# A change to a kernel

A Trainium2 kernel in raw Bass. Each change is traced through the code before it is run; then its result is given, and at the end why.

## The inputs

From the reference program:

~~~python
kernel_name = 'mk_adaln_attn_ffn_d1_seqx_r4_091a1c'
~~~

The reference program's inputs, by name, type and shape:

~~~text
x: float32 [32, 64, 1024]
itok_B_8_3872: int32 [32]
itok_B_0_15: int32 [32]
L0_cond_log_dt: float32 [64]
L0_cond_C: float32 [64, 64, 2]
L0_cond_log_A_real: float32 [64, 64]
L0_cond_A_imag: float32 [64, 64]
L0_cond_D: float32 [64]
L0_attn_Wq: float32 [1024, 1024]
L0_attn_Wk: float32 [256, 1024]
L0_attn_Wv: float32 [256, 1024]
L0_attn_Wo: float32 [1024, 1024]
L0_cond2_weights: float32 [16, 64, 64]
L0_ffn_W_base: float32 [1024, 1024]
L0_ffn_gate_W: float32 [8, 1024]
L0_ffn_A: float32 [8, 8, 1024]
L0_ffn_B: float32 [8, 1024, 8]
~~~

## The kernel

This version passes the check below. Parts that the changes do not touch are left out, as marked.

~~~python
from contextlib import ExitStack
import concourse.bass as bass
import numpy as np
from concourse import mybir
F32 = mybir.dt.float32
F32R = mybir.dt.float32r
I32 = mybir.dt.int32
U32 = mybir.dt.uint32
ALU = mybir.AluOpType
ACT = mybir.ActivationFunctionType
AX_X = mybir.AxisListType.X
P = 128
NB, S, L = 32, 64, 1024
TOK = NB * S
NJ = L // P
NMODE = 64
HD, NKV, REP = 32, 8, 4
# ... lines 18 to 21 left out
NPROJ = NE + NE * RANK
NBASE = NPROJ + L
# ... lines 24 to 26 left out
HB = 32
HGRP = 8
NHG = S // HGRP
HALF = P // 2
GP = HGRP // 2
KROW = P - 1 + L
ROUND = 12582912.0
# ... lines 34 to 48 left out
NCONST = _layout(("ident", P), ("cos", S), ("sin", S), ("causal", S), ("pos", NJ), ("step", HB),
                 ("off", 3), ("off_rad", 3), ("half_pi", 1), ("chan", 1), ("iota8", NE))
def constants():
# ... lines 52 to 56 left out
    put("ident", np.eye(P))
# ... lines 58 to 66 left out
    put("step", np.arange(HB)[None, :])
    im = (p >= NMODE)[:, None]
    off = np.concatenate([np.where(im, 0.5, 0.25), np.where(im, 0.25, 0.0), np.where(im, 0.0, 0.25)], axis=1)
    put("off", off)
    put("off_rad", off * SIN_SCALE)
# ... lines 72 to 75 left out
def across(ap, n):
    return ap.unsqueeze(1).to_broadcast([ap.shape[0], n, ap.shape[1]])
def along(ap, n):
    return ap.unsqueeze(2).to_broadcast([ap.shape[0], ap.shape[1], n])
def build(nc, x_conv, x_nat, lens, cond, modes, d_skip,
          w_qk, w_v, w_o, w_cond, w_ffn, w_b, consts, out):
    ctx = ExitStack()
    with ctx:
        def sb(name, shape, dt=F32, stack=ctx):
            return stack.enter_context(nc.sbuf_tensor(name, shape, dt))
        def signal(name):
            return ctx.enter_context(nc.semaphore(name))
        def signals(name, ring):
            return [signal(f"{name}{i}") for i in range(ring)]
        kpad = nc.dram_tensor("kpad", [S, KROW + 1], F32, kind="Internal")
# ... lines 91 to 93 left out
        x1_dram = nc.dram_tensor("x1_scratch", [TOK, L], F32, kind="Internal").ap()
        ps = ctx.enter_context(nc.psum_tensor("ps", [P, 8, 512], F32))
        cst = sb("cst", [P, NCONST])
        def C(name):
            at, n = CONSTS[name]
            return cst[:, at:at + n]
        s12 = ExitStack()
        y = [sb(f"y_{n}", [P, NJ, NB, S], F32R, s12) for n in ("hi", "lo")]
        WR = 3
        W_FIRST = 6
        wraw = sb("wraw", [P, WR, NJ * P], F32, s12)
        wsp = [sb(f"w12_{n}", [P, WR, NJ * P], F32R, s12) for n in ("hi", "lo")]
        s1 = ExitStack()
        TR = 3
        toep = sb("toep", [P, TR, L + HALF], F32, s1)
        XH, XR = 2, 2
        xc = sb("xc", [P, XR, 2, XH, NJ * NB], F32, s1)
# ... lines 111 to 116 left out
        d_at = sb("d_at", [P, NHG, 2], F32, s1)
        zeros = ym[0:S, 0, 0, 0:P - 1]
        GC = HGRP * HB
        ph = sb("ph", [P, 2, GC], F32, s1)
        mg = sb("mg", [P, 2, GC], F32, s1)
        rn = sb("rn", [P, 3, GC], F32, s1)
        ltab, rtab = ph[:, 0, :], ph[:, 1, :]
        ksb = sb("ksb", [P, 2, 2, GP * HB], F32, s1)
        s1.close()
        s2 = ExitStack()
        RR = 2
        rot = sb("rot", [P, RR, 512], F32, s2)
        rc = sb("rc", [P, RR, 512], F32, s2)
        SR = 3
        rf = sb("rf", [P, SR, 512], F32, s2)
        q_0 = sb("q_0", [P, 2, NQT, S], F32, s2)
        kc = sb("kc", [P, 2, NG, P], F32, s2)
        VR = 4
        vc = sb("vc", [P, VR, 4, 4, HD], F32, s2)
        CR = 3
        sc = sb("sc", [P, CR, 1024], F32, s2)
        stat = sb("stat", [P, CR, 3, 16], F32, s2)
        causal = sb("causal", [P, REP, S], F32, s2)
# ... lines 140 to 145 stand in the diff
            n = upto - sum(used.get(stack, []))
            take(stack, name, [P, n])
        def take(stack, name, shape, dt=F32):
            used.setdefault(stack, []).append(int(np.prod(shape[1:])))
            return sb(name, shape, dt, stack)
        Y_END = 2 * NJ * NB * S
        W_PART = WR * NJ * P
        ROPE_AT = Y_END + 3 * W_PART
        Q_AT = ROPE_AT + (2 * RR + SR) * 512
        QTOK = TOK // 4
        y_cols = [p[:].rearrange("p j b s -> p j (b s)") for p in y]
        def wo(part, t):
            return y_cols[part][:, 2 * (t % 4):2 * (t % 4) + 2, t // 4 * QTOK:(t // 4 + 1) * QTOK]
        over = ExitStack()
        take(over, "y_hi_again", [P, Y_END // 2])
# ... lines 161 to 164 left out
        def ot(part, i):
            return y_cols[part][:, 2 * (i % 2):2 * (i % 2) + 2, 2 * QTOK:3 * QTOK]
        s3 = ExitStack()
        def spare(name, part, j, shape):
            fill(s3, f"before_{name}", (part * NJ + j) * 4 * QTOK + 2 * QTOK)
            return take(s3, name, shape)
        xr = [spare(f"xr_{n}", 0, 4 + n, [P, L]) for n in range(3)]
        craw = spare("craw", 0, 7, [P, NPAIR, S])
        pr = spare("pr", 1, 4, [P, 2, 512])
        x1_first = spare("x1_0", 1, 5, [P, L])
# ... lines 175 to 183 left out
        x1_late = [take(s4, f"x1_{n}", [P, L]) for n in (2, 3)]
# ... lines 185 to 189 left out
        bexp_hi = take(s4, "bexp_hi", [2 * NH, L], F32R)
        bexp_lo = take(s4, "bexp_lo", [2 * NH, L], F32R)
        bexp_raw = take(s4, "bexp_raw", [2 * NH, L])
# ... lines 193 to 201 left out
        x1 = [x1_first, take(s4, "x1_1", [P, L])] + x1_late
# ... lines 203 to 213 left out
        s5.close()
        ld_cst, ld_prm, ld_len, ld_d = signal("ld_cst"), signal("ld_prm"), signal("ld_len"), signal("ld_d")
        ld_cond, ld_cmix = signal("ld_cond"), signal("ld_cmix")
        st_zero, st_first, st_k = signal("st_zero"), signals("st_first", GP), signals("st_k", 2 * XH)
        ld_near, ld_mid = signal("ld_near"), signal("ld_mid")
        ld_toep, ld_xc = signals("ld_toep", TR), signals("ld_xc", XR)
        ld_w = signals("ld_w", WR)
        st_stg = signals("st_stg", SR)
        ld_w3, ld_q, ld_k = signals("ld_w3", NQT), signals("ld_q", 2), signals("ld_k", 2)
        ld_v, ld_x = signals("ld_v", VR), signals("ld_x", 3)
        st_x1, st_last = signals("st_x1", 3), signal("st_last")
        ld_w4, ld_p4 = signals("ld_w4", NJ), signal("ld_p4")
        ld_x1, st_out = signals("ld_x1", 4), signals("st_out", 4)
        a_set, v_set, v_rho, v_ang, v_cs = [signal(n) for n in (
            "a_set", "v_set", "v_rho", "v_ang", "v_cs")]
# ... lines 229 to 234 stand in the diff
            "pe_k", "v_kl", "v_ke", "v_k")]
        pe_conv, v_mask, a_yhi, g_ylo = [signal(n) for n in (
            "pe_conv", "v_mask", "a_yhi", "g_ylo")]
        a_whi, g_wlo, pe_unit = [signal(n) for n in (
            "a_whi", "g_wlo", "pe_unit")]
        pe_v, v_v = signal("pe_v"), signal("v_v")
        pe_m, v_rot, v_rcos, g_rsin, g_rsum = [signal(n) for n in (
            "pe_m", "v_rot", "v_rcos", "g_rsin", "g_rsum")]
        a_w3, v_w3, g_w3 = [signal(n) for n in (
            "a_w3", "v_w3", "g_w3")]
        pe_s, v_sc, v_max, g_sub, a_exp, v_sum, v_rec, g_prob = [signal(n) for n in (
            "pe_s", "v_sc", "v_max", "g_sub", "a_exp", "v_sum", "v_rec", "g_prob")]
        v_pt, pe_o, a_othi, v_otlo, pe_y, a_pr, g_x1 = [signal(n) for n in (
            "v_pt", "pe_o", "a_othi", "v_otlo", "pe_y", "a_pr", "g_x1")]
        a_p4, g_p4, a_w4, v_w4 = [signal(n) for n in (
            "a_p4", "g_p4", "a_w4", "v_w4")]
        pe_mix, a_xfhi, v_xflo = [signal(n) for n in (
            "pe_mix", "a_xfhi", "v_xflo")]
        pe_f, v_gate, a_gate, v_h, pe_ht, a_hthi, v_htlo, pe_out, v_out = [signal(n) for n in (
            "pe_f", "v_gate", "a_gate", "v_h", "pe_ht", "a_hthi", "v_htlo", "pe_out", "v_out")]
        v_causal = signal("v_causal")
        v_wts, v_base = signal("v_wts"), signal("v_base")
        def bank(n):
            return ps[:, n, :]
# ... lines 259 to 261 left out
        def M(name):
            return t64[:, names64.index(name), :]
        LOGDT, LOGA, AIM, CRE, CIM = (prm[:, i, :] for i in range(5))
        def load_parameters(sp):
            for half in (slice(0, NMODE), slice(NMODE, P)):
                sp.dma_start(prm[half, :, :], modes).then_inc(ld_prm, 16)
            sp.dma_start(cst[:], consts).then_inc(ld_cst, 16)
            sp.wait_ge(g_zero, 2)
            sp.dma_start(kpad.ap()[:, 0:P - 1], zeros).then_inc(st_zero, 16)
            skip = d_skip.rearrange("(a g u k) -> k a g u", a=1, u=2, k=GP)
            for k in range(GP):
                sp.dma_start(d_at[k * HB:k * HB + 1, :, :], skip[k], allow_slow_non_contiguous=True).then_inc(ld_d, 16)
            sp.dma_start(len_i[:], lens.partition_broadcast(P)).then_inc(ld_len, 16)
            load_x_conv(sp, 0)
        def decay_rates(act):
# ... lines 277 to 281 left out
            act.activation(M("tanh"), M("rho"), ACT.Tanh, scale=0.5).then_inc(a_set, 1)
            act.activation(M("den"), M("ar"), ACT.Square).then_inc(a_set, 1)
            act.activation(M("aim2"), AIM, ACT.Square).then_inc(a_set, 1)
        def magnitudes(act, g):
            for i in range(2):
                act.wait_ge(g_mag, 2 * g + i + 1)
                act.activation(mg[:, i, :], mg[:, i, :], ACT.Exp).then_inc(a_mag, 1)
        def step_of(g):
            return g + 1
        def step_heads(step):
            return slice(step * GP, (step + 1) * GP) if step < 2 else slice((step - 1) * HGRP, step * HGRP)
        def step_cols(step):
            return slice(step * P, (step + 1) * P) if step < 2 else slice(0, GC)
        def sines(act, step):
            act.wait_ge(v_round, 3 * (step + 1))
            part = step_cols(step)
            for i in range(3):
                act.activation(rn[:, i, part], rn[:, i, part], ACT.Sin, scale=-SIN_SCALE,
                                          bias=C("off_rad")[:, i:i + 1]).then_inc(a_sin, 1)
        def first_magnitudes_and_sines(act):
            magnitudes(act, 0)
            act.wait_ge(v_ang, 1)
            act.wait_ge(ld_cst, 16)
            act.activation(M("sh"), M("r"), ACT.Sin, scale=0.5).then_inc(a_set, 1)
            act.activation(M("ch"), M("r"), ACT.Sin, scale=0.4999998, bias=C("half_pi")).then_inc(a_set, 1)
# ... lines 307 to 312 stand in the diff
                gp.wait_ge(g_rtab, 2)
            hs = slice(g * HGRP, (g + 1) * HGRP)
            for i, r in enumerate(("rho32", "rho")):
                gp.tensor_tensor(mg[:, i, :].rearrange("p (h s) -> p h s", s=HB), along(M(r)[:, hs], HB),
                                            across(C("step"), HGRP), ALU.mult).then_inc(g_mag, 1)
        def first_exponents(gp):
            gp.memset(zeros, 0.0).then_inc(g_zero, 1)
            gp.memset(d_at[:], 0.0).then_inc(g_zero, 1)
            gp.wait_ge(ld_cst, 16)
# ... lines 322 to 332 stand in the diff
            gp.wait_ge(g_set, link.n)
        link.n = 0
        def first_factors(gp):
            gp.wait_ge(a_set, 6)
            gp.tensor_tensor(M("den"), M("den"), M("aim2"), ALU.add).then_inc(g_den, 1)
            gp.tensor_tensor(M("em"), M("e1"), M("tanh"), ALU.mult)
            gp.tensor_tensor(M("u"), AIM, CRE, ALU.mult)
            gp.tensor_tensor(M("ua"), M("ar"), CIM, ALU.mult)
            link(gp, gp.tensor_tensor(M("w"), AIM, CIM, ALU.mult))
            gp.tensor_tensor(M("em"), M("em"), M("tanh"), ALU.add)
            link(gp, gp.tensor_tensor(M("u"), M("u"), M("ua"), ALU.add))
            gp.tensor_tensor(M("tanh"), M("e1"), M("e1"), ALU.add)
            link(gp, gp.tensor_tensor(M("ua"), M("ar"), CRE, ALU.mult))
            link(gp, gp.tensor_tensor(M("w"), M("w"), M("ua"), ALU.subtract))
            gp.wait_ge(a_set, 9)
            gp.tensor_tensor(M("sh2"), M("sh2"), M("e1"), ALU.mult)
# ... lines 349 to 354 left out
            if chain.n > 0:
                v.wait_ge(v_set, chain.n)
        chain.n = 0
        def phase_rates(v):
            v.wait_ge(a_set, 2)
            chain(v, v.scalar_tensor_tensor(M("rho"), M("ar"), -1.0, M("dt"), ALU.mult, ALU.mult))
            v.tensor_scalar(M("rho32"), M("rho"), float(HB), None, ALU.mult).then_inc(v_rho, 1)
            chain(v, v.tensor_tensor(M("th"), AIM, M("dt"), ALU.mult))
            chain(v, v.tensor_scalar(M("k"), M("th"), 1.0 / TWO_PI, ROUND, ALU.mult, ALU.add))
            chain(v, v.tensor_scalar(M("k"), M("k"), ROUND, None, ALU.subtract))
            chain(v, v.scalar_tensor_tensor(M("t0"), M("k"), -PI_A, M("th"), ALU.mult, ALU.add))
            chain(v, v.scalar_tensor_tensor(M("t1"), M("k"), -PI_B, M("t0"), ALU.mult, ALU.add))
            chain(v, v.scalar_tensor_tensor(M("r"), M("k"), -PI_C, M("t1"), ALU.mult, ALU.add))
            chain(v, v.tensor_scalar(M("vr"), M("r"), 1.0 / TWO_PI, None, ALU.mult))
            chain(v, v.tensor_scalar(M("t0"), M("vr"), float(HB), ROUND, ALU.mult, ALU.add))
# ... lines 370 to 386 stand in the diff
        def phases(v, step):
            phase_turns(v, step)
            phase_fractions(v, step)
        def first_tables(v):
            v.wait_ge(ld_cst, 16)
            phases(v, 0)
            v.wait_ge(g_den, 1)
            chain(v, v.reciprocal(M("den"), M("den")))
            v.wait_ge(g_set, 4)
            v.scalar_tensor_tensor(M("u"), M("u"), 2.0, M("den"), ALU.mult, ALU.mult)
            chain(v, v.scalar_tensor_tensor(M("w"), M("w"), 2.0, M("den"), ALU.mult, ALU.mult))
            v.wait_ge(g_fac, 1)
            v.tensor_tensor(M("t0"), M("sh"), M("u"), ALU.mult)
            v.tensor_tensor(M("t1"), M("em"), M("w"), ALU.mult)
            v.tensor_tensor(M("th"), M("sh"), M("w"), ALU.mult)
            chain(v, v.tensor_tensor(M("k"), M("em"), M("u"), ALU.mult))
            v.tensor_tensor(M("cr"), M("t0"), M("t1"), ALU.add)
            chain(v, v.tensor_tensor(M("ci"), M("th"), M("k"), ALU.subtract))
        def tables(v, step):
            part, hs = step_cols(step), step_heads(step)
            for i, c in enumerate(("cr", "ci")):
                v.wait_ge(a_sin, 3 * step + i + 1)
                w = rn[:, i, part].rearrange("p (h s) -> p h s", s=HB)
                chain(v, v.tensor_tensor(w, w, along(M(c)[:, hs], HB), ALU.mult))
            chain(v, v.tensor_tensor(rn[:, 0, part], rn[:, 0, part], rn[:, 1, part], ALU.subtract))
            v.wait_ge(a_mag, 2 if step < 2 else 2 * step)
            if step >= 2:
                v.wait_ge(pe_k, step)
            v.tensor_tensor(ltab[:, part], rn[:, 0, part], mg[:, 0, part], ALU.mult).then_inc(v_tab, 1)
# ... lines 416 to 443 stand in the diff
                    rows = slice(r * HALF, (r + 1) * HALF)
                    mm = pe.matmul(ps[:, 6 + r, cols], ltab[rows, cols], rtab[rows, cols], start=True, stop=True)
            mm.then_inc(pe_k, 1)
        def stored_before(g):
            return 16 * 2 * ((g + 1) // 2)
        def kernels_out(v, g):
            v.wait_ge(pe_k, step_of(g) + 1)
            if g == 2:
                for pair in range(GP):
                    v.wait_ge(st_first[pair], 16 * 2)
            if g > 2:
                for pair in range(XH):
                    v.wait_ge(st_k[g % 2 * XH + pair], stored_before(g - 2))
            k = ksb[:, g % 2, :, :]
            low = ps[:, 6, 0:GC].rearrange("p (u b) -> p u b", u=2)
            high = ps[:, 7, 0:GC].rearrange("p (u b) -> p u b", u=2)
# ... lines 460 to 466 stand in the diff
            eng.wait_ge(v_k, step_of(g) + 1)
            heads = kpad.ap()[g * HGRP:(g + 1) * HGRP, P - 1:P - 1 + L].rearrange("(u k) (a b) -> k a u b", u=2, b=HB)
            for pair in range(XH):
                for k in (pair, XH + pair):
                    eng.dma_start(heads[k], ksb[k * HB:(k + 1) * HB, g % 2, :, k * HB:(k + 1) * HB])\
                       .then_inc(st_k[g % 2 * XH + pair], 16)
        def kernels_stored(eng, n):
            g = n // GP
            if g == 0:
                eng.wait_ge(st_first[n], 16 * 2)
            else:
                eng.wait_ge(st_k[g % 2 * XH + n % XH], stored_before(g))
        def head(n, r):
            return n // XH * 2 * XH + r * XH + n % XH
        def load_x_conv(sp, t):
            if t >= XR:
                sp.wait_ge(pe_conv, (t - XR + 1) * XH)
            halves = x_conv.rearrange("(c q) h n -> q c h n", c=2)
            for r in range(2):
                first = head(t * XH, r)
                sp.dma_start(xc[r * HALF:(r + 1) * HALF, t % XR, :, :, :], halves[:, :, first:first + XH, :]).then_inc(ld_xc[t % XR], 16)
        FIRST_ROWS = [(0, 2 * P + HALF), (2 * P + HALF, NJ // 2 * P + HALF), (NJ // 2 * P + HALF, L + HALF)]
        ROW_HALVES = [(0, (L + HALF) // 2), ((L + HALF) // 2, L + HALF)]
# ... lines 490 to 493 left out
        def load_rows(eng, n, r, lo, hi, landed):
            eng.dma_start(toep[r * HALF:(r + 1) * HALF, n % TR, lo:hi],
                          bass.AP(kpad, head(n, r) * (KROW + 1) + lo, [[1, HALF], [1, hi - lo]])).then_inc(landed, 16)
        def load_first_toeplitz(eng, r):
            eng.wait_ge(st_zero, 16)
            kernels_stored(eng, 0)
            for (lo, hi), landed in zip(FIRST_ROWS, (ld_near, ld_mid, ld_toep[0])):
                load_rows(eng, 0, r, lo, hi, landed)
        def load_second_toeplitz(eng):
            kernels_stored(eng, 1)
            for r in range(2):
                load_rows(eng, 1, r, 0, L + HALF, ld_toep[1])
        def load_toeplitz(sp, n):
            if n - TR + 1 > 0:
                sp.wait_ge(pe_conv, n - TR + 1)
            for r in range(2):
                for lo, hi in ROW_HALVES:
                    load_rows(sp, n, r, lo, hi, ld_toep[n % TR])
        W_PIECES = 4
        W_COLS = NJ * P // W_PIECES
# ... lines 514 to 522 stand in the diff
                    load_x_conv(sp, t)
                kernels_stored(sp, n)
                load_toeplitz(sp, n)
                part, piece = divmod(n - W_FIRST + 1, W_PIECES)
                if 0 <= part < 3:
                    cols = slice(piece * W_COLS, (piece + 1) * W_COLS)
                    source = w_v[:, part * NJ * P:(part + 1) * NJ * P] if part < 2 else w_qk[0]
                    sp.dma_start(wraw[:, part, cols], source[:, cols]).then_inc(ld_w[part // 2 * 2], 16)
        def wide(pe, n, c, d, start, stop=False):
            at = d * P + (1 - c) * HALF
            for r in range(2):
                rows = slice(r * HALF, (r + 1) * HALF)
                mm = pe.matmul(ps[:, 2 * (n % 3) + r, d * NB:NJ * NB], toep[rows, n % TR, at:at + P],
                               xc[rows, n // XH % XR, 1 - c, n % XH, 0:(NJ - d) * NB],
                               start=start, stop=stop)
            return mm
        def narrow(pe, n, c, d, start, stop=False):
            for half in range(2):
                at = d * P + (1 + half - c) * HALF
                for r in range(2):
                    rows = slice(r * HALF, (r + 1) * HALF)
                    mm = pe.matmul(ps[half * HALF:(half + 1) * HALF, 2 * (n % 3) + r, d * NB:NJ * NB], toep[rows, n % TR, at:at + HALF],
                                   xc[rows, n // XH % XR, 1 - c, n % XH, 0:(NJ - d) * NB],
# ... lines 546 to 549 left out
        def convolve(pe, n):
            t = n // XH
# ... lines 552 to 560 left out
                    if n == 0 and (d, c) == (2, 0):
                        pe.wait_ge(ld_mid, 16 * 2)
                    if n == 0 and (d, c) == (4, 0):
                        pe.wait_ge(ld_toep[0], 16 * 2)
                    mm = wide(pe, n, c, d, start=((d, c) == WIDE[0]))
                for d, c in NARROW:
                    mm = narrow(pe, n, c, d, start=False, stop=((d, c) == NARROW[-1]))
            else:
                for d, c in [WIDE[0]] + NARROW:
                    mm = narrow(pe, n, c, d, start=((d, c) == WIDE[0]))
                for d, c in WIDE[1:]:
                    if n == 1 and (d, c) == WIDE[5]:
                        kernels_pe(pe, 1)
                    mm = wide(pe, n, c, d, start=False, stop=((d, c) == WIDE[-1]))
            mm.then_inc(pe_conv, 1)
        def keep_busy(pe, times, n):
# ... lines 577 to 586 stand in the diff
            keep_busy(pe, 1, 2 * P)
            for n in range(S // 2):
                convolve(pe, n)
                if n % GP == 3 and n // GP + 2 < NHG:
# ... lines 591 to 598 stand in the diff
            v.tensor_copy(len_f[:], len_i[:]).then_inc(v_len, 1)
            v.wait_ge(v_len, 1)
            v.tensor_tensor(valid[:], across(len_f[:], NJ), along(C("pos"), NB), ALU.is_gt).then_inc(v_valid, 1)
            v.wait_ge(v_valid, 1)
            tables(v, 1)
# ... lines 604 to 609 stand in the diff
                    kernels_out(v, g + 1)
                if k == 2 and g + 2 < NHG:
                    tables(v, step_of(g + 2))
                v.wait_ge(pe_conv, n + 1)
                if n - 1 > 0:
                    v.wait_ge(a_yhi, n - 1)
                if n - 1 > 0:
                    v.wait_ge(g_ylo, n - 1)
                pair = ps[:, 2 * (n % 3):2 * (n % 3) + 2, 0:NJ * NB]
                v.tensor_tensor(ym[:, n % 2, :, :], pair,
                                across(valid[:].rearrange("p j b -> p (j b)"), 2), ALU.mult).then_inc(v_mask, 1)
                if n == 0:
                    kernels_out(v, 1)
                if k == 0 and g + 2 < NHG:
                    phases(v, step_of(g + 2))
        def y_pair(part, n, i):
            return y[part][:, :, :, head(n, i)]
# ... lines 627 to 632 stand in the diff
            magnitudes(act, 1)
            sines(act, step_of(1))
            for n in range(S // 2):
                g = n // GP
                if n % GP == 1 and g + 2 < NHG:
                    magnitudes(act, g + 2)
                    sines(act, step_of(g + 2))
                if n % GP == 0 and 0 < g < NHG - 1:
                    store_kernels(act, g + 1)
                if n == W_FIRST + 9:
                    weight_hi(act, -1)
                if n == W_FIRST + 13:
                    weight_hi(act, 0)
                act.wait_ge(v_mask, n + 1)
                act.activation(y_pair(0, n, 0), ym_pair(n, 0), ACT.Copy)
                act.activation(y_pair(0, n, 1), ym_pair(n, 1), ACT.Copy).then_inc(a_yhi, 1)
                if n == 0:
                    store_kernels(act, 1)
        def conv_lo(gp):
            exponents(gp, 1)
            for n in range(S // 2):
                g = n // GP
                if n % GP == 0 and g + 2 < NHG:
# ... lines 656 to 666 left out
        def w_slot(m):
            return slice(0, 2) if m < 0 else slice((m + 2) % WR, (m + 2) % WR + 1)
        def w_loaded(eng, m):
            s = w_slot(m).start
            pieces = (2 * W_PIECES, 0, W_PIECES)[s]
            whole = 0 if m <= 0 else (m - 1) // WR + 1 if s == 0 else m // WR + (s == 1)
            eng.wait_ge(ld_w[s], 16 * (pieces + whole))
        def w_users(m):
            return 0 if m <= 0 else 1 if m < WR else m - WR + 2
        def load_weights(sp, m):
# ... lines 677 to 681 left out
            sp.dma_start(wraw[:, s, :], w_qk[m]).then_inc(ld_w[s], 16)
        def weight_hi(act, m):
# ... lines 684 to 686 left out
            act.activation(wsp[0][:, w_slot(m), :], wraw[:, w_slot(m), :], ACT.Copy).then_inc(a_whi, 1)
        def value_weight_lo(gp, part):
            gp.wait_ge(a_whi, 1)
            return gp.tensor_tensor(wsp[1][:, part, :], wraw[:, part, :], wsp[0][:, part, :].bitcast(F32), ALU.subtract)
        def weight_lo(gp, m):
            gp.wait_ge(a_whi, m + 2)
            gp.tensor_tensor(wsp[1][:, w_slot(m), :], wraw[:, w_slot(m), :],
# ... lines 694 to 705 left out
        def tile_done(eng, n):
            m, g = ORDER[n]
            if g < 3:
                eng.wait_ge(pe_m, sum(other < 3 for _, other in ORDER[:n + 1]))
            else:
                eng.wait_ge(pe_unit, m + 2)
        def stores_up_to(n):
            return 16 * (n // SR + 1)
        def stored(eng, n):
            eng.wait_ge(st_stg[n % SR], stores_up_to(n))
        def qkv_transfers(sp):
# ... lines 717 to 722 left out
            for i, (m, g) in enumerate(ORDER):
                n = NVB + i
                if i % 4 == 0 and i // 4 + WR < NU:
                    load_weights(sp, i // 4 + WR)
# ... lines 727 to 746 left out
                sp.wait_ge(g_rsum, i + 1)
                src = rf[:, n % SR, :]
                if m < NG:
                    sp.dma_start(k_dram[m, :, g * 512:(g + 1) * 512], src).then_inc(st_stg[n % SR], 16)
                else:
                    sp.dma_start(q_dram[8 * g:8 * g + 8, :, m - NG, :].rearrange("b p s -> p b s"), src.rearrange("p (b s) -> p b s", s=S)).then_inc(st_stg[n % SR], 16)
                if (m, g) == (Z, 0):
                    for last in range(n - SR + 1, n + 1):
                        stored(sp, last)
                    load_q(sp, 0)
                    for t in range(4):
                        load_w3(sp, t)
                    load_q(sp, 1)
            for n in range(NVB + 4 * NU - SR, NVB + 4 * NU):
                stored(sp, n)
        def qkv_matmuls(pe):
            yt = [p.rearrange("p j b s -> p j (b s)") for p in (y[0][:], y[1][:])]
            wv = [w[:, 0:2, :].rearrange("p a n -> p (a n)").rearrange("p (j d) -> p j d", j=NJ) for w in wsp]
            pe.wait_ge(v_ke, NHG + 1)
            pe.wait_ge(a_whi, 1)
            pe.wait_ge(g_wlo, 1)
            def value_tile(h, b0, b1, s0, s1):
                out = ps[:, h, :].rearrange("p (b s) -> p b s", s=S)[:, 0:b1 - b0, s0:s1]
                out = out if b0 == 0 else bank(h + NG * (b0 // 8))
                for j in range(NJ):
                    for a, b in PASSES:
                        mm = pe.matmul(out, wv[a][:, j, h * P:(h + 1) * P], y[b][:, j, b0:b1, s0:s1],
                                       start=(j == 0 and a + b == 0), stop=(j == NJ - 1 and a == 1))
                return mm
            pe.wait_ge(v_mask, S // 2 - 1)
            pe.wait_ge(a_yhi, S // 4)
            pe.wait_ge(g_ylo, S // 4)
            for h in range(NG):
                value_tile(h, 0, 8, 0, S // 2)
            pe.wait_ge(v_mask, S // 2)
            pe.wait_ge(a_yhi, S // 2)
            pe.wait_ge(g_ylo, S // 2)
# ... lines 784 to 810 left out
        def v_ready(eng, n):
            if n < NVB - 1:
                eng.wait_ge(pe_v, n + 1)
            else:
                eng.wait_ge(pe_unit, 1)
        def staging_free(eng, n):
            if n >= SR:
                stored(eng, n - SR)
# ... lines 819 to 835 left out
        def qkv_rope(v):
            swap = [(i + HD // 2) % HD for i in range(HD)]
            v.wait_ge(g_ylo, S // 2)
            v.tensor_copy(causal[:], across(C("causal"), REP)).then_inc(v_causal, 1)
# ... lines 840 to 843 left out
            for n in range(4 * NU):
                m, g = ORDER[n]
                lead = n - LEAD
                if lead == 0:
                    v.wait_ge(v_causal, 1)
                    scale(v, 0)
                    maximum(v, 0)
                    wo_lo(v, 0)
                if lead == 1:
                    scale(v, 1)
                    maximum(v, 1)
                    sums(v, 0)
                if lead == 2:
                    scale(v, 2)
# ... lines 858 to 863 left out
                if lead == 4:
                    scale(v, 3)
# ... lines 866 to 873 left out
                if lead == 6:
                    scale(v, 4)
# ... lines 876 to 882 left out
                v.tensor_tensor(rc[:, n % RR, :].rearrange("p (b s) -> p b s", s=S),
                                            acc.rearrange("p (b s) -> p b s", s=S), across(C("cos"), 8), ALU.mult).then_inc(v_rcos, 1)
            wo_lo(v, 6)
        def qkv_rope_sin(gp):
            for n in range(4 * NU):
# ... lines 888 to 910 left out
                gp.tensor_tensor(r, r, across(C("sin"), 8), ALU.mult).then_inc(g_rsin, 1)
# ... lines 912 to 914 left out
                gp.tensor_tensor(rf[:, (NVB + n) % SR, :], rot[:, n % RR, :], rc[:, n % RR, :], ALU.add).then_inc(g_rsum, 1)
# ... lines 916 to 921 left out
        def wo_split(eng, t):
            eng.wait_ge(a_w3, t + 1)
            if sum(n not in WO_GP for n in range(t + 1)) > 0:
                eng.wait_ge(v_w3, sum(n not in WO_GP for n in range(t + 1)))
            if sum(n in WO_GP for n in range(t + 1)) > 0:
                eng.wait_ge(g_w3, sum(n in WO_GP for n in range(t + 1)))
        def wo_hi(act, t):
            act.wait_ge(ld_w3[t], 16)
            act.activation(wo(0, t), wo_raw(t), ACT.Copy).then_inc(a_w3, 1)
        def wo_lo(eng, t):
            eng.wait_ge(a_w3, t + 1)
            ins = eng.tensor_tensor(wo(1, t), wo_raw(t), wo(0, t).bitcast(F32), ALU.subtract)
            ins.then_inc(g_w3 if t in WO_GP else v_w3, 1)
        def load_kv(sp, i):
# ... lines 936 to 940 left out
            for quad in range(4):
                G = quad // 2
                keys = v_dram[G, :, i * P:(i + 1) * P].rearrange("(g k) c -> k g c", g=4)
                sp.dma_start(vc[quad * HB:(quad + 1) * HB, i % VR, :, :, :].rearrange("p g a d -> p g (a d)"),
# ... lines 945 to 986 left out
        def scores(pe, u):
# ... lines 988 to 994 left out
            for rep in range(REP):
                for G in range(NG):
                    for g in range(4):
                        rows = slice(g * HD, (g + 1) * HD)
                        mm = pe.matmul(ps[G * S:(G + 1) * S, g, rep * S:(rep + 1) * S], q_sb[i % 2][rows, b, G * REP + rep, :],
                                       kc[rows, i % 2, G, b * S:(b + 1) * S], start=True, stop=True)
            mm.then_inc(pe_s, 1)
        def values(pe, u):
# ... lines 1003 to 1010 left out
            for j in range(2):
                for g in range(4):
                    for quad in range(4):
# ... lines 1014 to 1016 left out
                        rows = slice(quad * HB, (quad + 1) * HB)
                        mm = pe.matmul(ps[g * HD:(g + 1) * HD, quad, 256:384], vc[rows, i % VR, g, 2 * b + j, :],
                                       probs[rows, g, :, j, :], start=(j == 0), stop=(j == late))
# ... lines 1020 to 1024 left out
        def o_banks(G):
            return ps[:, 2 * G:2 * G + 2, 256:384].rearrange("p h (r q) -> p h r q", q=HB)
        def o_heads(part, u, G):
            b = u % 2
            return ot(part, u // 2)[:, G, :].rearrange("p (r h q) -> p h r q", r=REP, h=4)[:, 2 * b:2 * b + 2, :, :]
        def o_hi(act, u):
# ... lines 1031 to 1034 left out
            act.activation(o_heads(0, u, 0), o_banks(0), ACT.Copy)
            act.activation(o_heads(0, u, 1), o_banks(1), ACT.Copy).then_inc(a_othi, 1)
# ... lines 1037 to 1040 left out
        def project(pe, i, n):
# ... lines 1042 to 1048 left out
            for at in range(3 * NQT):
# ... lines 1050 to 1052 left out
                heads = ot(a, i)[:, t // REP, t % REP * P:(t % REP + 1) * P]
                mm = pe.matmul(ps[:, 6 + n, :], heads, wo(c, t)[:, n, :],
# ... lines 1055 to 1066 left out
        def scale(v, u):
            v.wait_ge(pe_s, u + 1)
            v.scalar_tensor_tensor(sc[:, u % CR, :].rearrange("p (g k) -> p g k", g=4), ps[:, 0:4, 0:256], INV_SQRT,
                                   across(causal[:].rearrange("p r k -> p (r k)"), 4), ALU.mult, ALU.add).then_inc(v_sc, 1)
# ... lines 1071 to 1073 left out
        def subtract_max(gp, u):
            gp.wait_ge(v_max, u + 1)
            gp.tensor_tensor(sc_groups(u), sc_groups(u), along(stat[:, u % CR, 0, :], S), ALU.subtract).then_inc(g_sub, 1)
# ... lines 1077 to 1079 left out
        def sums(v, u):
            v.wait_ge(a_exp, u + 1)
            v.tensor_reduce(stat[:, u % CR, 1, :], sc_groups(u), AX_X, ALU.add).then_inc(v_sum, 1)
            v.wait_ge(v_sum, u + 1)
            v.reciprocal(stat[:, u % CR, 2, :], stat[:, u % CR, 1, :]).then_inc(v_rec, 1)
        def normalise(gp, u):
            gp.wait_ge(v_rec, u + 1)
            gp.tensor_tensor(sc_groups(u), sc_groups(u), along(stat[:, u % CR, 2, :], S), ALU.mult).then_inc(g_prob, 1)
# ... lines 1088 to 1092 left out
        def attention_softmax(v):
            for w in STEPS:
                if w == 4:
                    v.wait_ge(ld_cond, 16)
                    for b in range(2):
                        r = slice(b * S, (b + 1) * S)
                        v.tensor_scalar(cidx[r, :], cidx_i[r, b::2], float(S), C("chan")[r, :],
                                                    ALU.mult, ALU.add).then_inc(v_cidx, 1)
                if w + CR < NUNIT:
                    scale(v, w + CR)
# ... lines 1103 to 1114 left out
        def add_residual(gp, i, n):
# ... lines 1116 to 1118 left out
            gp.tensor_tensor(x, pr[:, n, :], x, ALU.add).then_inc(g_x1, 1)
# ... lines 1120 to 1134 left out
        def take_projection(act, i, n):
# ... lines 1136 to 1138 left out
            act.activation(pr[:, n, :], bank(6 + n), ACT.Copy).then_inc(a_pr, 1)
# ... lines 1140 to 1158 left out
        def w4_place(t, part):
            return part if t < WB_EARLY else 1 - part
        W4_HALVES = (slice(0, NBASE // 2), slice(NBASE // 2, NBASE))
        def load_w4(sp, t, halves=W4_HALVES):
            for cols in halves:
                sp.dma_start(wb_raw[t][:, w4_place(t, 1), cols], w_ffn[:, t, cols]).then_inc(ld_w4[t], 16)
        def ffn_transfers(sp):
            sp.wait_ge(pe_y, 2 * NPAIR)
            for half in range(2):
                sp.dma_start(bexp_raw[half * NH:(half + 1) * NH, :], w_b).then_inc(ld_p4, 16)
# ... lines 1169 to 1175 left out
            for done, piece in enumerate(LAST_SMALL):
                lo, hi = JOINT[piece]
                sp.wait_ge(v_out, 3 * (NPAIR - 1) + done + 1)
                cols = slice(max(lo - NPROJ, 0), hi - NPROJ)
                sp.dma_start(out[(NPAIR - 1) * P:, cols], x1[(NPAIR - 1) % 4][:, cols]).then_inc(st_last, 16)
# ... lines 1181 to 1183 left out
        def mix_channels(pe, i):
# ... lines 1185 to 1192 left out
            for t in range(NJ):
                for half in range(2):
                    for b in range(2):
                        rows, at = slice(b * S, (b + 1) * S), t * P + half * HALF
                        mm = pe.matmul(ps[half * HALF:(half + 1) * HALF, b, t * S:(t + 1) * S],
                                       x1[i % 4][rows, at:at + HALF], craw[rows, i, :], start=True, stop=True)
            mm.then_inc(pe_mix, 1)
        def joint_bank(i, piece):
            return ps[:, 2 + 3 * (i % 2) + piece, :]
# ... lines 1202 to 1204 left out
        def joint(pe, i, half, pieces=(0, 1, 2), blocks=None):
            if half == 0:
# ... lines 1207 to 1212 left out
            for t in blocks or range(half * 4, half * 4 + 4):
# ... lines 1214 to 1224 left out
        def turn_h(pe, i):
            pe.wait_ge(v_h, i + 1)
            pe.wait_ge(v_base, i + 1)
            pe.transpose(turned_h(i), hw[:].rearrange("p a n -> p (a n)"), C("ident")).then_inc(pe_ht, 1)
# ... lines 1229 to 1259 left out
        def xf_batch(i, part, b):
            return xf[i % 2][:, part, :, b * S:(b + 1) * S]
        def mixed(b):
            return bank(b).rearrange("p (t d) -> p t d", d=S)
        def xf_hi(act, i):
# ... lines 1265 to 1267 left out
            for b in range(2):
                act.activation(xf_batch(i, 0, b), mixed(b), ACT.Copy).then_inc(a_xfhi, 1)
        def w4_hi(act, t):
            act.wait_ge(ld_w4[t], 16 * 2)
            act.activation(wb[t][:, w4_place(t, 0), :], wb_raw[t][:, w4_place(t, 1), :], ACT.Copy).then_inc(a_w4, 1)
# ... lines 1273 to 1276 left out
        def ffn_hi(act):
# ... lines 1278 to 1281 left out
            act.activation(bexp_hi[:], bexp_raw[:], ACT.Copy).then_inc(a_p4, 1)
            for i in range(NPAIR + 1):
                if i >= 1:
# ... lines 1285 to 1291 left out
                    act.activation(ht[:], turned_h(i - 1), ACT.Copy).then_inc(a_hthi, 1)
# ... lines 1293 to 1298 left out
        def gate(v, i):
# ... lines 1300 to 1306 left out
            v.tensor_tensor(x, joint_bank(i, 0)[:, NPROJ:JOINT[0][1]], x, ALU.add).then_inc(v_base, 1)
# ... lines 1308 to 1315 left out
            link(8, v.tensor_tensor(gs[:, 4:5], gt[:, 2, 0:1], gt[:, 2, 1:2], ALU.add))
            v.reciprocal(gs[:, 5:6], gs[:, 4:5]).then_inc(v_gate, 1)
            for k in range(2):
                ins = v.tensor_scalar(gt[:, 4 + k, :], C("iota8"), gt[:, 3, k:k + 1], gt[:, 2, k:k + 1],
# ... lines 1320 to 1322 left out
            link(11, v.tensor_tensor(gt[:, 6, :], gt[:, 4, :], gt[:, 5, :], ALU.add))
# ... lines 1324 to 1327 left out
            for copy in range(2):
                ins = v.tensor_tensor(hw[:, copy, :].rearrange("p (e r) -> p e r", r=RANK),
                                      joint_bank(i, 0)[:, NE:NPROJ].rearrange("p (e r) -> p e r", r=RANK),
                                      along(gt[:, 7, :], RANK), ALU.mult)
# ... lines 1332 to 1352 left out
        def add_experts(v, i):
            v.wait_ge(v_base, i + 1)
            for done, piece in enumerate(LAST_SMALL):
                lo, hi = JOINT[piece]
                v.wait_ge(pe_out, 3 * i + done + 1)
                x = x1[i % 4][:, max(lo - NPROJ, 0):hi - NPROJ]
                total = joint_bank(i, piece)[:, 0:hi - lo] if piece else own_experts(i)
                v.tensor_tensor(x, total, x, ALU.add).then_inc(v_out, 1)
# ... lines 1361 to 1397 left out
def _layouts(i):
    def head_rows(w, heads):
        return w.reshape(-1, HD, L)[heads].reshape(-1, L)
# ... lines 1401 to 1405 left out
    wo = i["L0_attn_Wo"].reshape(L, -1, HD)[:, q_heads].reshape(L, NQT, P)
    ffn = np.concatenate([i["L0_ffn_gate_W"], i["L0_ffn_A"].reshape(NE * RANK, L), i["L0_ffn_W_base"]])
    return [
        x.reshape(NB, S, NJ, P)[..., ::-1].transpose(3, 1, 2, 0).reshape(P, S, NJ * NB),
        x.reshape(TOK, L),
# ... lines 1411 to 1419 left out
        i["L0_ffn_B"].transpose(0, 2, 1).reshape(NE * RANK, L),
        constants(),
    ]
def kernel(**inputs):
# ... lines 1424 to 1431 left out
    out = nc.dram_tensor("out_dram", (TOK, L), F32, kind="ExternalOutput").ap()
    build(nc, *args, out)
    r = run_bass_kernel_spmd(nc, [arrays], core_ids=[0])
    return r.results[0]["out_dram"].reshape(NB, S, L)
~~~

## The check

Each version is built for the chip and then run in the instruction-level simulator with its race detector on. The run must end, and the outputs must be finite and agree with the reference within bounds. A version can fail by a data race, a semaphore race, a deadlock, NaN or inf, wrong values, a read of memory that it has not written, or a refusal by the build. The simulator fills memory that was never written with NaN and refuses most reads of bytes that still belong to an earlier tile.

## Change 1, to the kernel above

~~~diff
--- before.py
+++ after.py
@@ -140,6 +140,7 @@
         cidx_i = sb("cidx_i", [P, NB], I32, s2)
         cidx = sb("cidx", [P, NPAIR], U32, s2)
         s2.close()
+        skip_at = wraw[:, WR - 1, 0:2 * P].rearrange("p (h n) -> p h n", h=2)
         s12.close()
         used = {}
         def fill(stack, name, upto):
@@ -229,6 +230,7 @@
         g_zero, v_cidx, v_len, v_valid = [signal(n) for n in (
             "g_zero", "v_cidx", "v_len", "v_valid")]
         g_set, g_den, g_fac, g_rtab = [signal(n) for n in ("g_set", "g_den", "g_fac", "g_rtab")]
+        a_skip, g_ph = signal("a_skip"), signal("g_ph")
         g_mag, a_mag, v_ph, v_round, a_sin, v_tab = [signal(n) for n in (
             "g_mag", "a_mag", "v_ph", "v_round", "a_sin", "v_tab")]
         pe_k, v_kl, v_ke, v_k = [signal(n) for n in (
@@ -307,6 +309,9 @@
             act.wait_ge(a_set, 7)
             act.activation(M("sh2"), M("sh"), ACT.Square, scale=float(np.sqrt(2.0))).then_inc(a_set, 1)
             sines(act, 0)
+            act.wait_ge(ld_d, 16 * GP)
+            for half in range(2):
+                act.activation(skip_at[:, half, :], C("ident"), ACT.Copy, scale=d_at[:, 0, half:half + 1]).then_inc(a_skip, 1)
         def exponents(gp, g):
             if g > 0:
                 gp.wait_ge(v_tab, 2 * g)
@@ -322,11 +327,17 @@
             gp.wait_ge(v_rho, 1)
             exponents(gp, 0)
             first_factors(gp)
+            gp.wait_ge(v_ang, 1)
+            turns(gp, 1, g_ph)
             gp.wait_ge(a_mag, 2)
-            for step in range(2):
-                gp.wait_ge(a_sin, 3 * (step + 1))
-                part = step_cols(step)
-                gp.tensor_tensor(rtab[:, part], rn[:, 2, part], mg[:, 1, part], ALU.mult).then_inc(g_rtab, 1)
+            first_right_tables(gp, 0)
+            gp.wait_ge(g_ph, 2)
+            whole_turns(gp, 1, g_ph)
+            first_right_tables(gp, 1)
+        def first_right_tables(gp, step):
+            gp.wait_ge(a_sin, 3 * (step + 1))
+            part = step_cols(step)
+            gp.tensor_tensor(rtab[:, part], rn[:, 2, part], mg[:, 1, part], ALU.mult).then_inc(g_rtab, 1)
         def link(gp, ins):
             ins.then_inc(g_set, 1)
             link.n += 1
@@ -370,17 +381,27 @@
             chain(v, v.tensor_scalar(M("t1"), M("t0"), ROUND, None, ALU.subtract))
             v.scalar_tensor_tensor(M("v32"), M("vr"), float(HB), M("t1"), ALU.mult, ALU.subtract).then_inc(v_ang, 1)
             v.wait_ge(v_ang, 1)
-        def phase_turns(v, step):
+        def turns(eng, step, done):
             part = step_cols(step)
             for i, r in enumerate(("v32", "vr")):
-                v.tensor_tensor(ph[:, i, part].rearrange("p (h s) -> p h s", s=HB), along(M(r)[:, step_heads(step)], HB),
-                                across(C("step"), (part.stop - part.start) // HB), ALU.mult).then_inc(v_ph, 1)
-            v.wait_ge(v_ph, 5 * step + 2)
+                eng.tensor_tensor(ph[:, i, part].rearrange("p (h s) -> p h s", s=HB), along(M(r)[:, step_heads(step)], HB),
+                                  across(C("step"), (part.stop - part.start) // HB), ALU.mult).then_inc(done, 1)
+        def whole_turns(eng, step, done):
+            part = step_cols(step)
             for i, half in enumerate((0, 0, 1)):
-                v.tensor_scalar(rn[:, i, part], ph[:, half, part], C("off")[:, i:i + 1], ROUND, ALU.add, ALU.add).then_inc(v_ph, 1)
+                eng.tensor_scalar(rn[:, i, part], ph[:, half, part], C("off")[:, i:i + 1], ROUND, ALU.add, ALU.add).then_inc(done, 1)
+        def turned_before(step):
+            return 5 * (step - 1) if step > 1 else 0
+        def phase_turns(v, step):
+            turns(v, step, v_ph)
+            v.wait_ge(v_ph, turned_before(step) + 2)
+            whole_turns(v, step, v_ph)
         def phase_fractions(v, step):
             part = step_cols(step)
-            v.wait_ge(v_ph, 5 * step + 5)
+            if step == 1:
+                v.wait_ge(g_ph, 5)
+            else:
+                v.wait_ge(v_ph, turned_before(step) + 5)
             for i, half in enumerate((0, 0, 1)):
                 v.scalar_tensor_tensor(rn[:, i, part], rn[:, i, part], ROUND, ph[:, half, part],
                                        ALU.subtract, ALU.subtract).then_inc(v_round, 1)
@@ -416,28 +437,29 @@
             if step >= 2:
                 v.wait_ge(a_sin, 3 * step + 3)
                 v.tensor_tensor(rtab, rn[:, 2, :], mg[:, 1, :], ALU.mult).then_inc(v_tab, 1)
+        def skips_pe(pe, half):
+            pe.wait_ge(a_skip, half + 1)
+            pe.matmul(ps[:, 6, step_cols(half)], skip_at[:, half, :], C("ident"), start=True, stop=False)
         def first_kernels_pe(pe, half):
             pe.wait_ge(v_tab, half + 1)
             pe.wait_ge(g_rtab, half + 1)
             cols = step_cols(half)
-            pe.matmul(ps[:, 6, cols], ltab[:, cols], rtab[:, cols], start=True, stop=True).then_inc(pe_k, 1)
+            pe.matmul(ps[:, 6, cols], ltab[:, cols], rtab[:, cols], start=False, stop=True).then_inc(pe_k, 1)
         def first_kernels_out(v, half):
             v.wait_ge(pe_k, half + 1)
-            k = ksb[:, 0, half:half + 1, :]
-            v.tensor_copy(k, ps[:, 6, step_cols(half)].unsqueeze(1)).then_inc(v_ke, 1)
-            v.wait_ge(v_ke, half + 1)
-            k0 = k.rearrange("p u (i b) -> p u i b", b=HB)[:, :, :, 0]
-            v.tensor_tensor(k0, k0, along(d_at[:, 0, half:half + 1], GP), ALU.add).then_inc(v_k, 1)
-        def store_first_kernels(eng, half):
+            v.tensor_copy(ksb[:, 0, half:half + 1, :], ps[:, 6, step_cols(half)].unsqueeze(1)).then_inc(v_k, 1)
+        def store_first_kernels(eng, half, heads):
             eng.wait_ge(v_k, half + 1)
-            heads = kpad.ap()[half * GP:(half + 1) * GP, P - 1:P - 1 + L].rearrange("k (a b) -> k a b", b=HB)
-            for pair in range(XH):
-                for k in (pair, XH + pair):
-                    eng.dma_start(heads[k], ksb[k * HB:(k + 1) * HB, 0, half, k * HB:(k + 1) * HB])\
-                       .then_inc(st_first[half * XH + pair], 16)
+            rows = kpad.ap()[half * GP:(half + 1) * GP, P - 1:P - 1 + L].rearrange("k (a b) -> k a b", b=HB)
+            for k in heads:
+                eng.dma_start(rows[k], ksb[k * HB:(k + 1) * HB, 0, half, k * HB:(k + 1) * HB])\
+                   .then_inc(st_first[half * XH + k % XH], 16)
         def kernels_pe(pe, g):
             pe.wait_ge(v_tab, 2 * (g + 1))
-            pe.wait_ge(v_ke, step_of(g))
+            if g == 1:
+                pe.wait_ge(v_k, 2)
+            else:
+                pe.wait_ge(v_ke, g - 1)
             for u in range(2):
                 cols = slice(u * P, (u + 1) * P)
                 for r in range(2):
@@ -460,7 +482,7 @@
             v.tensor_copy(k, low).then_inc(v_kl, 1)
             v.wait_ge(v_kl, g)
             v.tensor_tensor(k, k, high, ALU.add).then_inc(v_ke, 1)
-            v.wait_ge(v_ke, step_of(g) + 1)
+            v.wait_ge(v_ke, g)
             k0 = k.rearrange("p u (i b) -> p u i b", b=HB)[:, :, :, 0]
             v.tensor_tensor(k0, k0, along(d_at[:, g, :], GP), ALU.add).then_inc(v_k, 1)
         def store_kernels(eng, g):
@@ -514,9 +536,9 @@
         def conv_loads(sp):
             for t in range(1, XR):
                 load_x_conv(sp, t)
-            store_first_kernels(sp, 0)
+            store_first_kernels(sp, 0, (0, 1, 3))
             load_first_toeplitz(sp, 0)
-            store_first_kernels(sp, 1)
+            store_first_kernels(sp, 1, (0, 2, 1, 3))
             for n in range(2, S // 2):
                 t = (n - TR + 1) // XH + XR - 1
                 if n - TR + 1 > 0 and (n - TR + 1) % XH == 0 and t < S // 2 // XH:
@@ -577,10 +599,15 @@
             for _ in range(times):
                 pe.matmul(ps[0:min(n, P), 5, 0:n], C("ident")[:, 0:min(n, P)], cst[:, 0:n], start=True, stop=True)
         def conv_matmuls(pe):
+            pe.wait_ge(ld_cst, 16)
+            pe.wait_ge(v_round, 3)
+            keep_busy(pe, 3, 2 * P)
+            skips_pe(pe, 0)
+            keep_busy(pe, 2, HB)
             first_kernels_pe(pe, 0)
-            pe.wait_ge(ld_cst, 16)
-            keep_busy(pe, 2, 2 * P)
-            keep_busy(pe, 22, HB)
+            skips_pe(pe, 1)
+            keep_busy(pe, 1, 2 * P)
+            keep_busy(pe, 16, HB)
             first_kernels_pe(pe, 1)
             keep_busy(pe, 12, HB)
             kernels_stored(pe, 0)
@@ -591,8 +618,6 @@
                     kernels_pe(pe, n // GP + 2)
         def conv_masks(v):
             tables(v, 0)
-            phase_turns(v, 1)
-            v.wait_ge(ld_d, 16 * GP)
             first_kernels_out(v, 0)
             phase_fractions(v, 1)
             v.wait_ge(ld_len, 16)
@@ -604,6 +629,7 @@
             first_kernels_out(v, 1)
             phases(v, step_of(1))
             tables(v, step_of(1))
+            v.wait_ge(ld_d, 16 * GP)
             for n in range(S // 2):
                 g, k = n // GP, n % GP
                 if k == 0 and 0 < g < NHG - 1:
@@ -627,6 +653,7 @@
         def ym_pair(n, i):
             return ym[:, n % 2, i, :].rearrange("p (j b) -> p j b", b=NB)
         def conv_hi(act):
+            store_first_kernels(act, 0, (2,))
             sines(act, 1)
             load_first_toeplitz(act, 1)
             load_second_toeplitz(act)
~~~

### Trace

1. The hunks in order.
 - `skip_at` aliases `wraw` slot 2, columns 0:256.
 - New semaphores `a_skip`, `g_ph`.
 - ACT writes `skip_at` twice from `ident`, scaled by `d_at[:, 0, half]`.
 - GpSimd takes step 1's `turns` and `whole_turns` (`ph`, `rn` columns 128:256) around `first_right_tables`.
 - The Vector helpers are split; `turned_before` renumbers `v_ph`; step 1 waits on `g_ph`.
 - `skips_pe` opens a group in PSUM bank 6, and `first_kernels_pe` becomes `start=False`.
 - `first_kernels_out` is one copy incrementing `v_k`, no longer `v_ke`. `store_first_kernels` takes a head list. `kernels_pe` and `kernels_out` are renumbered for `v_ke`.
 - The SP stores are split (0,1,3) and (0,2,1,3), with head 2 of half 0 on ACT.
 - The PE opening is rearranged, `conv_masks` loses `phase_turns(v, 1)`, and its `ld_d` wait moves down.

2. `skip_at` bytes. Who else writes `wraw` slot 2? `conv_loads` does so at part 2, where `n - 6 + 1 = 8`, so n = 13. That load follows `load_toeplitz(sp, 13)`, which waits `pe_conv >= 11`. The PE issued both skip matmuls before any `convolve`, and matmuls complete in program order, so they have read the bytes. The alias is ordered.

3. Is the value right? `d_at` is zeroed, then rows k*32 are loaded under `ld_d` (GP = 4 DMAs, 64), and ACT waits `16 * GP`. `skip_at[p, m] = ident[p, m] * d[p]`, so the matmul against `ident` gives d[p] on the diagonal. The old code added d at row k*32, columns i*32, and only block i = k is stored. The diagonal entry (k*32, k*32) is exactly that element. SBUF fp32 operands and a `[P,1]` scale are legal for ACT.

4. Accumulation bits. Skip 0 has `start=True` on bank 6 columns 0:128 and clears the bank's bits. `keep_busy` writes bank 5 only. Kernel 0 with `start=False` adds. Skip 1 then clears bank 6's bits while group 0 is already finished; the Trainium skill page on PSUM says that clears bits and leaves data. Kernel 1 adds onto columns 128:256. The sums are correct.

5. Does anything separate skip 1 from the Vector read of bank 6? PE: `first_kernels_pe(pe, 0)`, then `skips_pe(pe, 1)` waiting only `a_skip >= 2`. Vector: `v.wait_ge(pe_k, 1)`, then a copy from `ps[:, 6, 0:128]`. Formerly the second write to bank 6 waited `v_tab >= 2`, issued by Vector after its copy. Now a PE write to columns 128:256 and a Vector read of columns 0:128 share bank 6 in all four quadrants with nothing between them. The columns are disjoint, yet the Trainium skill page on PSUM treats same bank and quadrant as a collision. Whether they meet depends on timing, since ACT may raise `a_skip` to 2 early or late. This stands as a possible B.

6. GpSimd phases. `turns(gp, 1, g_ph)` waits `v_ang >= 1`; `vr` precedes `v32` on the Vector chain. It writes `ph` columns 128:256, while step 0 uses 0:128. `gp.wait_ge(g_ph, 2)` precedes `whole_turns`, which brings `g_ph` to 5. Vector waits 5 before the fractions. `rtab` for step 1 waits `a_sin >= 6`, hence `v_round >= 6`, so `ph` has been read by then. Ordered.

7. `v_ph` counts. Step 0 waits 2 and 5. Step 2 has `turned_before(2) = 5` and waits 7 and 10. Step 3 waits 12 and 15. They match five increments per Vector step.

8. Start-up cycle? Vector `first_kernels_out(v, 0)` needs `pe_k` 1, hence `v_tab` 1, `g_rtab` 1 and `a_skip` 1. GpSimd reaches `first_right_tables(gp, 0)` needing `a_mag` 2 and `a_sin` 3, and ACT's `sines(act, 0)` needs `v_round` 3 from `phases(v, 0)`. ACT then stores head 2 after `v_k` 1, before `sines(act, 1)`. No ring forms here.

9. Stores. For half 0, heads 0 and 2 go to `st_first[0]`, and 1 and 3 to `st_first[1]`; for half 1, indices 2 and 3. Each totals 32, which every waiter demands in full. The SP and ACT queues sharing one semaphore do no harm at the full count.

10. `v_k`: two first copies give 1 and 2, then `kernels_out(v, g)` gives g + 2. `store_kernels` waits `step_of(g) + 1 = g + 2`. Consistent. `kernels_pe(pe, 1)` waits `v_k` 2, so both copies are out of bank 6.

11. `v_ke`: who increments it now? Only `v.tensor_tensor(k, k, high, ALU.add).then_inc(v_ke, 1)` in `kernels_out`. Calls: g = 1 at n = 0; then `if k == 0 and 0 < g < NHG - 1` with NHG = 64 / 8 = 8 gives kernels 2 to 7. That is seven increments. The local waits `v_ke >= g` (1 to 7) and `g - 1` (1 to 6) fit.

12. Are there other waiters on `v_ke`? `qkv_matmuls` begins with `pe.wait_ge(v_ke, NHG + 1)`, which is 9. Before the change, two increments from `first_kernels_out` plus seven made exactly 9. No hunk alters this line, and both first increments have become `v_k`. The final value is 7, so PE never passes the wait. No value or projection matmul runs, `pe_v` and `pe_unit` stay at zero, and the engines waiting on them stop. The passing code's exact match at 9 leaves no room for another increment in the omitted lines.

13. Remaining places. `v.wait_ge(ld_d, 16 * GP)` still precedes `kernels_out(v, 1)`, the first Vector read of `d_at`. `keep_busy` reads `cst` after `ld_cst`.

14. Weighing. The unreachable wait for 9 against a total of 7 stops PE on every schedule at the start of the qkv phase. The bank 6 overlap comes earlier in time but depends on timing and on detection by bank rather than by bytes. The certain fault ranks first, so the forecast is a hang, with the bank conflict as the alternative.

Verdict before the run: it deadlocks (chance of passing: 3 in 100).

### Result

The version failed with a data race.

~~~text
PsumBankConflict: PSUM bank conflict (core 0): DVE READ(ps) and the earlier PE WRITE(ps) both use PSUM bank 6, partitions 0-31, and nothing orders them: the earlier instruction is PE instruction #8 and engine DVE is only synchronized with PE instructions through #7.
Prior Instruction I-4044 :  PE Matmult wait:S[a_skip]>=2 out=[dt.float32@ps_set+3200:[[4096, 128], [1, 128]]] in=[dt.float32@cst_set:[[376, 128], [1, 128]], dt.float32@wraw_set+2176:[[3072, 128], [1, 128]]] start_tensor_calc=True stop_tensor_calc=False tile_size=(128, 128) tile_position=(0, 0) 
Current Instruction I-2320 : DVE TensorCopy wait:S[pe_k]>=1 out=[dt.float32@ksb_set:[[512, 128], [1, 128]]] in=[dt.float32@ps_set+3072:[[4096, 128], [1, 128]]]  update:S[v_k]++1
~~~

## Trying a fix

Step 5 found it: PE matmul I-4044, waiting only `a_skip` 2, writes bank 6 unordered with Vector copy I-2320. `v_k` 1 marks that copy done, so PE must await it. Step 12's stale wait, `v_ke` 9 against seven increments, needs `NHG - 1`.

~~~diff
--- before.py
+++ after.py
@@ -606,4 +606,5 @@
             keep_busy(pe, 2, HB)
             first_kernels_pe(pe, 0)
+            pe.wait_ge(v_k, 1)
             skips_pe(pe, 1)
             keep_busy(pe, 1, 2 * P)
@@ -790,5 +791,5 @@
             yt = [p.rearrange("p j b s -> p j (b s)") for p in (y[0][:], y[1][:])]
             wv = [w[:, 0:2, :].rearrange("p a n -> p (a n)").rearrange("p (j d) -> p j d", j=NJ) for w in wsp]
-            pe.wait_ge(v_ke, NHG + 1)
+            pe.wait_ge(v_ke, NHG - 1)
             pe.wait_ge(a_whi, 1)
             pe.wait_ge(g_wlo, 1)
~~~

The copy that raises `v_k` to 1 needs only `pe_k` 1, which PE gives before the new wait, so no ring forms. The second `v_k` increment needs `pe_k` 2, after the wait. `kernels_out` raises `v_ke` seven times, once for each g from 1 to 7, so the qkv wait is met exactly. The remaining risk is another `v_ke` waiter in left-out lines, or a later fault that the conflict hid. Chance of passing: 88 in 100.

The patched version passed the check.

The run confirms the two hunks together; neither was run alone, and the patched version was not run on a chip. The wait cures the conflict and keeps the change, giving up the overlap of skip 1 with the copy. "PE must await it" is too strong: using bank 7 for half 1's skip, kernel and copy would also separate them.

## Why change 1 failed

The Trainium skill page on PSUM has two engines kept apart by bank and quadrant, whichever columns they touch, and the check asks for an order between them, not for an overlap in time. Before the change, `v_tab` 2 gave that order. A run on a chip can go wrong too: the page reports `PSUM_COLLISION` and wrong read data when such accesses overlap. Whether these two overlap in time was not measured.

The trace in hindsight. Step 14 went wrong. Step 5 had found the exact pair, but step 14 ranked it below the hang because it "depends on timing and on detection by bank rather than by bytes". That assumed that the detector needs an actual overlap, or compares bytes. Step 5 had already shown that nothing stood between the two accesses. That missing order holds on every schedule, so the race was as certain as the hang and came earlier in the program. Step 5's closing phrase, "a possible B", carried the same mistake.

Step 12's count holds on the printed lines, but the failing run stopped before that wait, so the hang itself was not run. Its last sentence is wrong: `wait_ge` also passes above 9, so the exact match does not rule out another increment in the omitted lines. The patched version waits for `NHG - 1`, which is 7, and passes there.

To carry over. When two engines access the same PSUM bank and quadrant, even on different columns, name what orders the two accesses. If nothing does, count it as a certain race under the check and rank it by program position against a later hang.
